# A change to a kernel

A Trainium2 kernel in Tile. Each change is traced through the code before it is run; then its result is given, and at the end why.

## The reference

~~~python
import numpy as np
import jax
import jax.numpy as jnp
def _softmax(x, axis=-1):
    return jax.nn.softmax(x, axis=axis)
def _gelu(x):
    return jax.nn.gelu(x, approximate=True)
def _silu(x):
    return jax.nn.silu(x)
def _sigmoid(x):
    return jax.nn.sigmoid(x)
def _layernorm(x, axis=-1, eps=1e-5):
    m = jnp.mean(x, axis=axis, keepdims=True)
    v = jnp.var(x, axis=axis, keepdims=True)
    return (x - m) / jnp.sqrt(v + eps)
def _scatter_add(tgt, idx, src, axis=0):
    return tgt.at[idx].add(src)
def _segment_sum(src, seg, n):
    return jax.ops.segment_sum(src, seg, n)
kernel_name = 'mk_adj_preln_d2_adj_256_2c36fb'
def setup_inputs(seed: int = 0):
    np.random.seed(seed)
    _w = jnp.asarray
    def _rec_inputs():
        import jax
        import jax.numpy as jnp
        _gk = jax.random.key(seed)
        x = -0.0005207 + 1.001 * jax.random.normal(jax.random.fold_in(_gk, 1), (16, 1024, 256), jnp.float32)
        _a = jax.random.bernoulli(jax.random.fold_in(_gk, 2), 0.015625, (16, 1024, 1024))
        _a = jnp.logical_or(_a, jnp.swapaxes(_a, -1, -2))
        _a = jnp.logical_or(_a, jnp.eye(1024, dtype=bool))
        adj = _a.astype(jnp.int32)
        return x, adj
    x, adj = _rec_inputs()
    def _L0_gnn_setup():
        import jax, jax.numpy as jnp
        import numpy as np
        B, N, D, H = (4, 2048, 256, 8)
        HD = D // H
        DFF = 4 * D
        EPS = 1e-05
        def layer_norm(x, gamma, beta):
            mu = jnp.mean(x, axis=-1, keepdims=True)
            var = jnp.mean(jnp.square(x - mu), axis=-1, keepdims=True)
            return (x - mu) * jax.lax.rsqrt(var + EPS) * gamma + beta
        key = jax.random.key(seed)
        ks = jax.random.split(key, 10)
        x = jax.random.normal(ks[0], (B, N, D), dtype=jnp.float32)
        adj = jax.random.randint(ks[1], (B, N, N), 0, 2).astype(jnp.int32)
        idx = jnp.arange(N)
        adj = adj.at[:, idx, idx].set(1)
        gamma1 = 1.0 + 0.02 * jax.random.normal(ks[2], (D,), dtype=jnp.float32)
        beta1 = 0.02 * jax.random.normal(ks[3], (D,), dtype=jnp.float32)
        gamma2 = 1.0 + 0.02 * jax.random.normal(ks[4], (D,), dtype=jnp.float32)
        beta2 = 0.02 * jax.random.normal(ks[5], (D,), dtype=jnp.float32)
        W1 = 0.02 * jax.random.normal(ks[6], (D, DFF), dtype=jnp.float32)
        b1 = 0.01 * jax.random.normal(ks[7], (DFF,), dtype=jnp.float32)
        W2 = 0.02 * jax.random.normal(ks[8], (DFF, D), dtype=jnp.float32)
        b2 = 0.01 * jax.random.normal(ks[9], (D,), dtype=jnp.float32)
        return {'x': x, 'adj_matrix': adj, 'gamma1': gamma1, 'beta1': beta1, 'gamma2': gamma2, 'beta2': beta2, 'W1': W1, 'b1': b1, 'W2': W2, 'b2': b2}
    _L0_gnn_all = _L0_gnn_setup()
    _L0_gnn_in = {k: v for k, v in _L0_gnn_all.items() if k in ('gamma1', 'beta1', 'gamma2', 'beta2', 'W1', 'b1', 'W2', 'b2', )}
    del _L0_gnn_all
    def _L1_gnn_setup():
        import jax, jax.numpy as jnp
        import numpy as np
        B, N, F_IN, F_OUT = (1, 8192, 256, 256)
        ALPHA = 0.2
        NEG_INF = -9000000000000000.0
        key = jax.random.key(seed)
        ks = jax.random.split(key, 8)
        feat = jax.random.normal(ks[0], (B, N, F_IN), dtype=jnp.float32)
        adj = jax.random.randint(ks[1], (B, N, N), 0, 2, dtype=jnp.int32)
        s = 1.414 * (6.0 / (F_IN + F_OUT)) ** 0.5
        W = jax.random.uniform(ks[2], (F_IN, F_OUT), minval=-s, maxval=s, dtype=jnp.float32)
        a_1 = jax.random.normal(ks[3], (F_OUT, 1), dtype=jnp.float32) * 0.1
        a_2 = jax.random.normal(ks[4], (F_OUT, 1), dtype=jnp.float32) * 0.1
        a_12 = jax.random.normal(ks[5], (F_OUT, F_OUT), dtype=jnp.float32) * (1.0 / F_OUT ** 0.5)
        W_1 = jax.random.uniform(ks[6], (F_IN, F_OUT), minval=-s, maxval=s, dtype=jnp.float32)
        W_2 = jax.random.uniform(ks[7], (F_IN, F_OUT), minval=-s, maxval=s, dtype=jnp.float32)
        return {'feat': feat, 'adj': adj, 'W': W, 'a_1': a_1, 'a_2': a_2, 'a_12': a_12, 'W_1': W_1, 'W_2': W_2}
    _L1_gnn_all = _L1_gnn_setup()
    _L1_gnn_in = {k: v for k, v in _L1_gnn_all.items() if k in ('W', 'a_1', 'a_2', 'a_12', 'W_1', 'W_2', )}
    del _L1_gnn_all
    return {
        "x": x,
        "adj": adj,
        "L0_gnn_gamma1": _L0_gnn_in["gamma1"],
        "L0_gnn_beta1": _L0_gnn_in["beta1"],
        "L0_gnn_gamma2": _L0_gnn_in["gamma2"],
        "L0_gnn_beta2": _L0_gnn_in["beta2"],
        "L0_gnn_W1": _L0_gnn_in["W1"],
        "L0_gnn_b1": _L0_gnn_in["b1"],
        "L0_gnn_W2": _L0_gnn_in["W2"],
        "L0_gnn_b2": _L0_gnn_in["b2"],
        "L1_gnn_W": _L1_gnn_in["W"],
        "L1_gnn_a_1": _L1_gnn_in["a_1"],
        "L1_gnn_a_2": _L1_gnn_in["a_2"],
        "L1_gnn_a_12": _L1_gnn_in["a_12"],
        "L1_gnn_W_1": _L1_gnn_in["W_1"],
        "L1_gnn_W_2": _L1_gnn_in["W_2"],
    }
def reference(x, adj, L0_gnn_gamma1, L0_gnn_beta1, L0_gnn_gamma2, L0_gnn_beta2, L0_gnn_W1, L0_gnn_b1, L0_gnn_W2, L0_gnn_b2, L1_gnn_W, L1_gnn_a_1, L1_gnn_a_2, L1_gnn_a_12, L1_gnn_W_1, L1_gnn_W_2):
    import jax
    import jax.numpy as jnp
    def _L0_gnn_ref(x, adj_matrix, gamma1, beta1, gamma2, beta2, W1, b1, W2, b2):
        import jax, jax.numpy as jnp
        import numpy as np
        B, N, D, H = (4, 2048, 256, 8)
        HD = D // H
        DFF = 4 * D
        EPS = 1e-05
        def layer_norm(x, gamma, beta):
            mu = jnp.mean(x, axis=-1, keepdims=True)
            var = jnp.mean(jnp.square(x - mu), axis=-1, keepdims=True)
            return (x - mu) * jax.lax.rsqrt(var + EPS) * gamma + beta
        b_, n_, d_ = x.shape
        normed = layer_norm(x, gamma1, beta1)
        qkv = normed.reshape(b_, n_, H, HD).transpose(0, 2, 1, 3)
        scale = 1.0 / jnp.sqrt(jnp.asarray(HD, dtype=x.dtype))
        scores = jnp.einsum('bhqd,bhkd->bhqk', qkv, qkv) * scale
        mask = adj_matrix[:, None, :, :] > 0
        masked = jnp.where(mask, scores, -jnp.inf)
        attn = jax.nn.softmax(masked, axis=-1)
        out = jnp.einsum('bhqk,bhkd->bhqd', attn, qkv)
        out = out.transpose(0, 2, 1, 3).reshape(b_, n_, d_)
        x = x + out
        y = layer_norm(x, gamma2, beta2)
        mlp = jax.nn.gelu(y @ W1 + b1, approximate=False) @ W2 + b2
        return x + mlp
    def _L1_gnn_ref(feat, adj, W, a_1, a_2, a_12, W_1, W_2):
        import jax, jax.numpy as jnp
        import numpy as np
        B, N, F_IN, F_OUT = (1, 8192, 256, 256)
        ALPHA = 0.2
        NEG_INF = -9000000000000000.0
        h = jnp.matmul(feat, W)
        Ax = jnp.matmul(h, a_1)
        Ay = jnp.matmul(h, a_2)
        A_xy = jnp.matmul(jnp.matmul(h, a_12), jnp.swapaxes(h, 1, 2))
        logits = jnp.swapaxes(Ax, 1, 2) + Ay + A_xy
        e = jax.nn.leaky_relu(logits, negative_slope=ALPHA)
        e = jnp.where(adj > 0, e, NEG_INF)
        attention = jax.nn.softmax(e, axis=-1)
        h_prime = jnp.matmul(attention, feat)
        h_out = jnp.matmul(feat, W_1) + jnp.matmul(h_prime, W_2)
        return jax.nn.elu(h_out)
    h = jnp.maximum(_layernorm(x, axis=-1), 0.0)
    x = x + _L0_gnn_ref(h, adj, L0_gnn_gamma1, L0_gnn_beta1, L0_gnn_gamma2, L0_gnn_beta2, L0_gnn_W1, L0_gnn_b1, L0_gnn_W2, L0_gnn_b2)
    h = jnp.maximum(_layernorm(x, axis=-1), 0.0)
    x = x + _L1_gnn_ref(h, adj, L1_gnn_W, L1_gnn_a_1, L1_gnn_a_2, L1_gnn_a_12, L1_gnn_W_1, L1_gnn_W_2)
    return x
~~~

## The kernel

This version passes the check below. Parts that the changes do not touch are left out, as marked.

~~~python
import math
from contextlib import ExitStack
import concourse.bass as bass
import concourse.tile as tile
from concourse import mybir
from concourse.masks import make_identity
from concourse._compat import with_exitstack
F32 = mybir.dt.float32
BF16 = mybir.dt.bfloat16
I32 = mybir.dt.int32
AF = mybir.ActivationFunctionType
ALU = mybir.AluOpType
P = 128
EPS = 1e-5
NEG = -(2.0**53)
ALPHA = 0.2
@with_exitstack
def general_path(
    ctx: ExitStack,
    tc: tile.TileContext,
    x: bass.AP,
    adj: bass.AP,
# ... lines 23 to 37 left out
):
    nc = tc.nc
    B, N, D = x.shape
    DFF = W1.shape[1]
    H, HD = 8, D // 8
    SLOT = 64
    NT = N // P
    NPAIR = H // 2
    DC = D // P
    FC = DFF // P
    QW = 512
    NQH = N // QW
    TPH = QW // P
    SCALE = 1.0 / math.sqrt(HD)
    const = ctx.enter_context(tc.tile_pool(name="const", bufs=1))
    xp = ctx.enter_context(tc.tile_pool(name="xp", bufs=2))
    adjp = ctx.enter_context(tc.tile_pool(name="adjp", bufs=2))
    mqp = ctx.enter_context(tc.tile_pool(name="mqp", bufs=NT + 2))
    mkp = ctx.enter_context(tc.tile_pool(name="mkp", bufs=NT))
    bigp = ctx.enter_context(tc.tile_pool(name="bigp", bufs=3))
    midp = ctx.enter_context(tc.tile_pool(name="midp", bufs=5))
    rowp = ctx.enter_context(tc.tile_pool(name="rowp", bufs=5))
    tmpp = ctx.enter_context(tc.tile_pool(name="tmpp", bufs=2))
    smallp = ctx.enter_context(tc.tile_pool(name="smallp", bufs=3))
    psc = ctx.enter_context(tc.tile_pool(name="psc", bufs=3, space=bass.MemoryType.PSUM))
    psm = ctx.enter_context(tc.tile_pool(name="psm", bufs=2, space=bass.MemoryType.PSUM))
    def sc_tile(name):
        return psc.tile([P, 2, QW], F32, tag="sc", name=name)
    def ps_tile(shape, name, dtype=F32):
        return psm.tile(shape, dtype, tag="ps", name=name)
    def load_x():
        xt = xp.tile([P, NT, D], F32, tag="x", name=f"x_{b}")
        nc.sync.dma_start(xt, x[bass.ds(bi, 1)].rearrange("o (t p) d -> p (o t) d", p=P))
        return xt
    def load_mask(t):
        a = adjp.tile([P, N], I32, tag="adj", name=f"adj_{b}_{t}")
        nc.sync.dma_start(a, adj[bass.ds(bi, 1), t * P : (t + 1) * P, :].rearrange("o p k -> p (o k)"))
        m = mqp.tile([P, N], BF16, tag="mq", name=f"mq_{b}_{t}")
        nc.vector.tensor_scalar(m, a, 0.0, NEG, op0=ALU.is_le, op1=ALU.mult)
        return m
    ident = const.tile([P, P], F32, name="ident")
    make_identity(nc, ident)
    identb = const.tile([P, P], BF16, name="identb")
    nc.vector.tensor_copy(identb, ident)
    mhalf = const.tile([P, NT], F32, name="mhalf")
    nc.gpsimd.memset(mhalf, -0.5)
    def broadcast_row(src, name):
        t = const.tile([P, D], F32, name=name)
        nc.scalar.dma_start(t, bass.AP(tensor=src.tensor, offset=src.offset, ap=[[0, P], [1, D]]))
        return t
    def columns(src, n, name):
        t = const.tile([P, n], F32, name=name)
        nc.scalar.dma_start(t, bass.AP(tensor=src.tensor, offset=src.offset, ap=[[1, P], [P, n]]))
        return t
    def weight(src, name):
        k, n = src.shape
        t = const.tile([P, k // P, n], F32, name=name)
        nc.scalar.dma_start(t, src.rearrange("(c p) n -> p c n", p=P))
        return t
# ... lines 97 to 105 left out
    w2 = weight(W2, "w2")
# ... lines 107 to 110 left out
    def norm_stats(src, nt, name):
        st = smallp.tile([P, nt, nc.vector.BN_STATS_DIM], F32, tag="st", name=f"st_{name}")
        mv = smallp.tile([P, nt, nc.vector.BN_AGGR_DIM], F32, tag="mv", name=f"mv_{name}")
        for t in range(nt):
            nc.vector.bn_stats(st[:, t, :], src[:, t, :])
            nc.vector.bn_aggr(mv[:, t, :], st[:, t, :])
        ve = smallp.tile([P, nt], F32, tag="ve", name=f"ve_{name}")
        nc.vector.tensor_scalar_add(ve, mv[:, :, 1], EPS)
        rs = smallp.tile([P, nt], F32, tag="rs", name=f"rs_{name}")
        nc.gpsimd.tensor_tensor(rs, ve, mhalf[:, :nt], op=ALU.pow)
        return mv, rs
    def normalize(dst, src, mv, rs, t):
        nc.vector.tensor_scalar(
            dst, src, mv[:, t, 0:1], rs[:, t : t + 1], op0=ALU.subtract, op1=ALU.mult
        )
    b = 0
    with tc.For_i(0, B, 1) as bi:
# ... lines 128 to 130 left out
        h = midp.tile([P, NT, D], F32, tag="mid", name=f"h_{b}")
# ... lines 132 to 134 left out
        va = bigp.tile([P, NT, H, SLOT], F32, tag="big", name=f"va_{b}")
# ... lines 136 to 138 left out
        kT = bigp.tile([P, NPAIR, N], F32, tag="big", name=f"kT_{b}")
        for t in range(NT):
            nrm = tmpp.tile([P, D], F32, tag="w1", bufs=4, name=f"nrm_{b}_{t}")
# ... lines 142 to 154 left out
        qT = bigp.tile([P, NPAIR, N], F32, tag="big", name=f"qT_{b}")
        for t in range(NT):
            mx = smallp.tile([P, H], F32, tag="mx", name=f"mx_{b}_{t}")
# ... lines 158 to 181 left out
            bad = smallp.tile([P, H], F32, tag="bad", name=f"bad_{b}_{t}")
            nc.vector.tensor_scalar(bad, mx, 1.0e23, 0.0, op0=ALU.mult, op1=ALU.mult)
            qa = tmpp.tile([P, H, SLOT], F32, tag="w2", name=f"qa_{b}_{t}")
# ... lines 185 to 193 left out
        for kt in range(NT):
# ... lines 195 to 197 left out
            m = mkp.tile([P, N], BF16, tag="mk", name=f"mk_{b}_{kt}")
            nc.scalar.copy(m, pt.rearrange("p t q -> p (t q)"))
            mk.append(m)
        def scores(pr, qh, kt):
            sc = sc_tile(f"s2_{b}_{pr}_{qh}_{kt}")
            qs = slice(qh * QW, (qh + 1) * QW)
            for j in range(2):
                nc.tensor.matmul(sc[:, j, :], identb, mk[kt][:, qs], start=True, stop=False)
            for j in range(2):
                r = j * SLOT
                nc.tensor.matmul(
                    sc[:, j, :],
                    kT[r : r + HD + 1, pr, kt * P : (kt + 1) * P],
                    qT[r : r + HD + 1, pr, qs],
                    start=False,
                    stop=True,
                )
            e = rowp.tile([P, 2, QW], F32, tag="row", name=f"e_{b}_{pr}_{qh}_{kt}")
            nc.scalar.activation(e, sc, AF.Exp, scale=SCALE)
            return e
        o_ps = {}
        def weigh(pr, qh, kt, e):
            if kt == 0:
                o_ps[pr, qh] = ps_tile([P, QW], f"o_{b}_{pr}_{qh}")
            o = o_ps[pr, qh]
            for j in range(2):
                nc.tensor.matmul(
                    o[j * SLOT : (j + 1) * SLOT, :],
                    va[:, kt, 2 * pr + j, :],
                    e[:, j, :],
                    start=(kt == 0),
                    stop=(kt == NT - 1),
                )
            if kt < NT - 1:
                return
            os = tmpp.tile([P, QW], F32, tag="w2", name=f"os_{b}_{pr}_{qh}")
            nc.vector.tensor_copy(os, o)
            pt = ps_tile([P, TPH, 2, SLOT], f"pto_{b}_{pr}_{qh}")
            for t in range(TPH):
                nc.tensor.transpose(
                    pt[:, t].rearrange("p j s -> p (j s)"), os[:, t * P : (t + 1) * P], ident
                )
            rl = smallp.tile([P, TPH, 2], F32, tag="rl", name=f"rl_{b}_{pr}_{qh}")
            nc.vector.reciprocal(rl, pt[:, :, :, HD])
            ot = tmpp.tile([P, TPH, 2, HD], F32, tag="w1", bufs=4, name=f"ot_{b}_{pr}_{qh}")
            nc.vector.tensor_mul(
                ot, pt[:, :, :, :HD], rl.unsqueeze(3).to_broadcast([P, TPH, 2, HD])
            )
            hs = h[:, qh * TPH : (qh + 1) * TPH, pr * 2 * HD : (pr + 1) * 2 * HD]
            nc.gpsimd.tensor_add(hs, hs, ot.rearrange("p t j d -> p t (j d)"))
        units = [(pr, qh, kt) for pr in range(NPAIR) for qh in range(NQH) for kt in range(NT)]
        before = None
# ... lines 250 to 256 left out
        for qh in range(NQH):
            y = rowp.tile([P, TPH, D], F32, tag="row", name=f"y_{b}_{qh}")
            yT = midp.tile([P, DC, QW], F32, tag="mid", name=f"yT_{b}_{qh}")
# ... lines 260 to 276 left out
            hid = bigp.tile([P, FC, QW], F32, tag="big", name=f"hid_{b}_{qh}")
# ... lines 278 to 291 left out
            for t in range(TPH):
                po = ps_tile([P, D], f"po_{b}_{qh}_{t}")
                for f in range(FC):
                    nc.tensor.matmul(
                        po,
                        hid[:, f, t * P : (t + 1) * P],
                        w2[:, f, :],
                        start=(f == 0),
                        stop=(f == FC - 1),
# ... lines 301 to 304 left out
        fT = midp.tile([P, DC, N], F32, tag="mid", name=f"fT_{b}")
        for qh in range(NQH):
            ft = rowp.tile([P, TPH, D], F32, tag="row", name=f"ft_{b}_{qh}")
            for t in range(TPH):
                normalize(ft[:, t, :], xt[:, qh * TPH + t, :], mv, rs, qh * TPH + t)
            for dc in range(DC):
                pt = ps_tile([P, TPH, P], f"ptf_{b}_{qh}_{dc}")
                for t in range(TPH):
                    nc.tensor.transpose(pt[:, t, :], ft[:, t, dc * P : (dc + 1) * P], ident)
# ... lines 314 to 316 left out
        hT = midp.tile([P, DC, N], F32, tag="mid", name=f"hT_{b}")
        tT = midp.tile([P, DC, N], F32, tag="mid", name=f"tT_{b}")
        def project(dst, wt, src, name, bias=None):
            for oc in range(DC):
                pp = sc_tile(f"{name}_{b}_{oc}")
                for dc in range(DC):
                    for qh in range(NQH):
                        nc.tensor.matmul(
                            pp[:, qh, :],
                            wt[:, dc, oc * P : (oc + 1) * P],
                            src[:, dc, qh * QW : (qh + 1) * QW],
                            start=(dc == 0),
                            stop=(dc == DC - 1),
                        )
                pf = pp.rearrange("p c q -> p (c q)")
                if bias is None:
                    nc.scalar.copy(dst[:, oc, :], pf)
                else:
                    nc.vector.tensor_scalar_add(dst[:, oc, :], pf, bias[:, oc : oc + 1])
        project(hT, wl, fT, "phT")
        project(tT, wa, hT, "ptT", a1c)
        pay = ps_tile([P, NT], f"pay_{b}")
        for t in range(NT):
            for dc in range(DC):
# ... lines 341 to 347 left out
        ay = smallp.tile([P, NT], F32, tag="ay", name=f"ay_{b}")
        nc.vector.tensor_copy(ay, pay)
        gw = midp.tile([P, NT, D], F32, tag="mid", name=f"gw_{b}")
        for t0 in range(0, NT, 2):
            pg = ps_tile([P, 2, D], f"pg_{b}_{t0}")
            for t in range(t0, t0 + 2):
                for dc in range(DC):
# ... lines 355 to 362 left out
        def logits(t):
# ... lines 364 to 373 left out
            e = rowp.tile([P, N], F32, tag="row", name=f"e1_{b}_{t}")
# ... lines 375 to 377 left out
            m1 = smallp.tile([P, 3], F32, tag="m1", name=f"m1_{b}_{t}")
            nc.vector.tensor_tensor_reduce(
                e, e, mq[t], 1.0, -3.0e38, op0=ALU.add, op1=ALU.max, accum_out=m1[:, 0:1]
            )
            nc.vector.scalar_tensor_tensor(e, e, ALPHA, e, op0=ALU.mult, op1=ALU.max)
# ... lines 383 to 386 left out
            l1 = smallp.tile([P, 2], F32, tag="l1", name=f"l1_{b}_{t}")
            nc.scalar.activation(e, e, AF.Exp, bias=m1[:, 2:3], accum_out=l1[:, 0:1])
            nc.vector.reciprocal(l1[:, 1:2], l1[:, 0:1])
            return e, l1
        def attend(t, e, l1):
            pt = sc_tile(f"ptp_{b}_{t}").rearrange("p c (k q) -> p (c k) q", q=P)
            for kt in range(NT):
                nc.tensor.transpose(pt[:, kt, :], e[:, kt * P : (kt + 1) * P], ident)
            pT = rowp.tile([P, NT, P], F32, tag="row", name=f"pT_{b}_{t}")
            nc.scalar.copy(pT[:, : NT // 2], pt[:, : NT // 2])
            nc.vector.tensor_copy(pT[:, NT // 2 :], pt[:, NT // 2 :])
            pf = ps_tile([P, D], f"pf_{b}_{t}")
            for dc in range(DC):
                nc.tensor.matmul(
# ... lines 401 to 406 left out
            z = tmpp.tile([P, D], F32, tag="w1", bufs=4, name=f"z_{b}_{t}")
            nc.scalar.copy(z, pf)
            pa = ps_tile([P, D], f"pa_{b}_{t}")
            for kt in range(NT):
                nc.tensor.matmul(
                    pa, pT[:, kt, :], gw[:, kt, :], start=(kt == 0), stop=(kt == NT - 1)
                )
            nc.vector.scalar_tensor_tensor(z, pa, l1[:, 1:2], z, op0=ALU.mult, op1=ALU.add)
            en = tmpp.tile([P, D], F32, tag="w1", bufs=4, name=f"en_{b}_{t}")
            nc.vector.tensor_scalar_min(en, z, 0.0)
            nc.scalar.activation(en, en, AF.Exp)
            nc.vector.tensor_scalar_add(en, en, -1.0)
            nc.vector.scalar_tensor_tensor(z, z, 0.0, en, op0=ALU.max, op1=ALU.add)
            nc.gpsimd.tensor_add(z, z, xt[:, t, :])
            nc.sync.dma_start(out[bass.ds(bi, 1), t * P : (t + 1) * P, :].rearrange("o p d -> p (o d)"), z)
        before = None
        for t in range(NT):
# ... lines 424 to 449 left out
):
    nc = tc.nc
    B, N, D = x.shape
    DFF = W1.shape[1]
    H, HD = 8, D // 8
    GH = 4
    NG = H // GH
    NT = N // P
    DC = D // P
    FC = DFF // P
    QW = 512
    NQH = N // QW
    TPH = QW // P
    CW = 256
    NCH = N // CW
    TPC = CW // P
    SCALE = 1.0 / math.sqrt(HD)
    pool = lambda name, bufs, **kw: ctx.enter_context(tc.tile_pool(name=name, bufs=bufs, **kw))
    const = pool("const", 1)
    xap = pool("xap", 2)
    xbp = pool("xbp", NT + 2)
    adjp = pool("adjp", 2)
    mqp = pool("mqp", 2)
    mkp = pool("mkp", 2)
    hp = pool("hp", 2)
    vp = pool("vp", 2)
    midp = pool("midp", 3)
    ep = pool("ep", 4)
    lp1 = pool("lp1", 2)
    tmpp = pool("tmpp", 2)
    smallp = pool("smallp", 3)
    psc = pool("psc", 1, space=bass.MemoryType.PSUM)
    pso = pool("pso", 1, space=bass.MemoryType.PSUM)
    psm = pool("psm", 2, space=bass.MemoryType.PSUM)
    def ps_tile(shape, name, dtype=F32):
        return psm.tile(shape, dtype, tag="ps", name=name)
    def load_mask(b, t, tag, bufs):
        m = mqp.tile([P, N], BF16, tag=tag, bufs=bufs, name=f"{tag}_{b}_{t}")
        for c in range(0, N, QW):
            a = adjp.tile([P, QW], I32, tag="adj", name=f"adj_{tag}_{b}_{t}_{c}")
            nc.sync.dma_start(a, adj[b, t * P : (t + 1) * P, c : c + QW])
            nc.vector.tensor_scalar(m[:, c : c + QW], a, 0.0, NEG, op0=ALU.is_le, op1=ALU.mult)
        return m
    ident = const.tile([P, P], F32, name="ident")
    make_identity(nc, ident)
    identb = const.tile([P, P], BF16, name="identb")
    nc.vector.tensor_copy(identb, ident)
    ones = const.tile([P, HD], F32, name="ones")
    nc.gpsimd.memset(ones, 1.0)
    mhalf = const.tile([P, NT], F32, name="mhalf")
    nc.gpsimd.memset(mhalf, -0.5)
    def broadcast_row(src, name):
        t = const.tile([P, D], F32, name=name)
        nc.scalar.dma_start(t, bass.AP(tensor=src.tensor, offset=src.offset, ap=[[0, P], [1, D]]))
        return t
    def columns(src, n, name):
        t = const.tile([P, n], F32, name=name)
        nc.scalar.dma_start(t, bass.AP(tensor=src.tensor, offset=src.offset, ap=[[1, P], [P, n]]))
        return t
    def weight(src, name, pad=0):
        k, n = src.shape
        t = const.tile([P, k // P, n + pad], F32, name=name)
        nc.scalar.dma_start(t[:, :, :n], src.rearrange("(c p) n -> p c n", p=P))
        return t
    g1 = broadcast_row(gamma1, "g1")
    be1 = broadcast_row(beta1, "be1")
# ... lines 516 to 521 left out
    w1 = weight(W1, "w1")
    w2 = weight(W2, "w2")
    wo1 = weight(W_1, "wo1")
    wo2 = weight(W_2, "wo2", pad=2)
    wm = const.tile([P, DC, D], F32, name="wm")
    w_a1 = const.tile([P, DC], F32, name="w_a1")
    def staged(src, name):
        t = ep.tile([P, DC, D], F32, tag="e", name=name)
        nc.scalar.dma_start(t, src.rearrange("(c p) n -> p c n", p=P))
        return t
    def transposed(src, name):
        dst = ep.tile([P, DC, D], F32, tag="e", name=name)
        for oc in range(DC):
            pt = ps_tile([P, DC, P], f"p_{name}_{oc}")
            for ic in range(DC):
                nc.tensor.transpose(pt[:, ic, :], src[:, ic, oc * P : (oc + 1) * P], ident)
            nc.vector.tensor_copy(dst[:, oc, :], pt.rearrange("p c q -> p (c q)"))
        return dst
    def product(dst, lhs, rhs, n, name):
        for oc in range(DC):
            pp = ps_tile([P, n], f"p_{name}_{oc}")
            for kc in range(DC):
                nc.tensor.matmul(
                    pp,
                    lhs[:, kc, oc * P : (oc + 1) * P],
                    rhs[:, kc, :n],
                    start=(kc == 0),
                    stop=(kc == DC - 1),
                )
            nc.vector.tensor_copy(dst[:, oc, :], pp)
    wT = transposed(staged(W, "wl"), "wT")
    waT = transposed(staged(a_12, "wa"), "waT")
    wb = ep.tile([P, DC, D], F32, tag="e", name="wb")
# ... lines 555 to 557 left out
    product(wo2[:, :, D : D + 1], wT, a2c.unsqueeze(2), 1, "w_a2")
    nc.gpsimd.memset(wo2[:, :, D + 1 : D + 2], 0.0)
    def norm_stats(srcs, name):
        nt = len(srcs)
        st = smallp.tile([P, nt, nc.vector.BN_STATS_DIM], F32, tag="st", name=f"st_{name}")
        mv = smallp.tile([P, nt, nc.vector.BN_AGGR_DIM], F32, tag="mv", name=f"mv_{name}")
        for t in range(nt):
            nc.vector.bn_stats(st[:, t, :], srcs[t])
            nc.vector.bn_aggr(mv[:, t, :], st[:, t, :])
        ve = smallp.tile([P, nt], F32, tag="ve", name=f"ve_{name}")
        nc.vector.tensor_scalar_add(ve, mv[:, :, 1], EPS)
        rs = smallp.tile([P, nt], F32, tag="rs", name=f"rs_{name}")
        nc.gpsimd.tensor_tensor(rs, ve, mhalf[:, :nt], op=ALU.pow)
        return mv, rs
    def normalize(dst, src, mv, rs, t):
        nc.vector.tensor_scalar(
            dst, src, mv[:, t, 0:1], rs[:, t : t + 1], op0=ALU.subtract, op1=ALU.mult
        )
    hs = {}
    def prologue(b, st):
        h = hs[b] = hp.tile([P, NT, D], F32, tag="h", name=f"h_{b}")
        for t0 in range(0, NT, TPC):
            xa = xap.tile([P, TPC, D], F32, tag="xa", name=f"xa_{b}_{t0}")
# ... lines 581 to 589 left out
        va = st["va"] = vp.tile([P, NT, D], F32, tag="va", name=f"va_{b}")
        kT = st["kT"] = vp.tile([P, NG, N], F32, tag="kT", name=f"kT_{b}")
        for t0 in range(0, NT, TPC):
            mv, rs = norm_stats([h[:, t0 + i, :] for i in range(TPC)], f"b{b}_{t0}")
            for i in range(TPC):
                t = t0 + i
                nrm = tmpp.tile([P, D], F32, tag="w1", bufs=4, name=f"nrm_{b}_{t}")
                normalize(nrm, h[:, t, :], mv, rs, i)
                nc.gpsimd.tensor_mul(nrm, nrm, g1)
                nc.gpsimd.tensor_add(va[:, t, :], nrm, be1)
            yield
            for i in range(TPC):
                t = t0 + i
                pt = ps_tile([P, NG, P], f"ptk_{b}_{t}")
                for g in range(NG):
                    nc.tensor.transpose(pt[:, g, :], va[:, t, g * P : (g + 1) * P], ident)
                nc.scalar.copy(kT[:, :, t * P : (t + 1) * P], pt)
            yield
    def turn_masks(b, qh, st):
        m = st[qh] = mkp.tile([P, NT, QW], BF16, tag="mk", name=f"mk_{b}_{qh}")
        ahead = load_mask(b, qh * TPH, "mqa", 2)
        for t in range(TPH):
            mq, ahead = ahead, None
            if t + 1 < TPH:
                ahead = load_mask(b, qh * TPH + t + 1, "mqa", 2)
            yield
            pt = ps_tile([P, NT, P], f"ptm_{b}_{qh}_{t}", BF16)
            for kt in range(NT):
                nc.tensor.transpose(pt[:, kt, :], mq[:, kt * P : (kt + 1) * P], identb)
            nc.scalar.copy(m[:, :, t * P : (t + 1) * P], pt)
    scored, summed = [], []
    def finish(b, qh, g, cs):
        h = hs[b]
        pts = []
        for n, c in cs:
            pt = ps_tile([P, TPH, P], f"pt{n}_{b}_{g}_{qh}")
            for t in range(TPH):
                nc.tensor.transpose(pt[:, t, :], c[:, t * P : (t + 1) * P], ident)
            pts.append(pt.rearrange("p t (j d) -> p t j d", d=HD))
        rl = smallp.tile([P, TPH, GH], F32, tag="rl", name=f"rl_{b}_{g}_{qh}")
        nc.vector.reciprocal(rl, pts[0][:, :, :, 0])
        ot = tmpp.tile([P, TPH, GH, HD], F32, tag="w2", bufs=3, name=f"ot_{b}_{g}_{qh}")
        nc.vector.tensor_mul(ot, pts[1], rl.unsqueeze(3).to_broadcast([P, TPH, GH, HD]))
        ho = h[:, qh * TPH : (qh + 1) * TPH, g * P : (g + 1) * P]
        nc.gpsimd.tensor_add(ho, ho, ot.rearrange("p t j d -> p t (j d)"))
    def attention(b, st):
        va, kT = st["va"], st["kT"]
        def scores(qh, g, kt):
            qs = slice(qh * QW, (qh + 1) * QW)
            sc = psc.tile([P, GH, QW], F32, tag="sc", name=f"s_{b}_{g}_{qh}_{kt}")
            for j in range(GH):
                r = slice(j * HD, (j + 1) * HD)
                nc.tensor.matmul(
                    sc[:, j, :],
                    kT[r, g, kt * P : (kt + 1) * P],
                    kT[r, g, qs],
                    start=True,
                    stop=True,
                )
            mb = st[qh][:, kt, :].unsqueeze(1).to_broadcast([P, 2, QW])
            es = []
            for i in range(2):
                e = ep.tile([P, 2, QW], F32, tag="e", name=f"e_{b}_{g}_{qh}_{kt}_{i}")
                nc.vector.tensor_tensor(e, sc[:, 2 * i : 2 * i + 2, :], mb, op=ALU.add)
                nc.scalar.activation(e, e, AF.Exp, scale=SCALE)
                es.append(e)
            return es
        acc = {}
        def weigh(qh, g, kt, es):
            if kt == 0:
                acc[g, qh] = [
                    pso.tile([P, QW], F32, tag=n, name=f"{n}_{b}_{g}_{qh}") for n in ("o", "den")
                ]
            o, den = acc[g, qh]
            for dst, lhs in (
                (o, [va[:, kt, (g * GH + j) * HD : (g * GH + j + 1) * HD] for j in range(GH)]),
                (den, [ones] * GH),
            ):
                for j in range(GH):
                    nc.tensor.matmul(
                        dst[j * HD : (j + 1) * HD, :],
                        lhs[j],
                        es[j // 2][:, j % 2, :],
                        start=(kt == 0),
                        stop=(kt == NT - 1),
                    )
            if kt < NT - 1:
                return
            cs = []
            for src, n in ((den, "ds"), (o, "os")):
                c = tmpp.tile([P, QW], F32, tag="w2", bufs=3, name=f"{n}_{b}_{g}_{qh}")
                (nc.vector.tensor_copy if n == "os" else nc.scalar.copy)(c, src)
                cs.append((n, c))
            summed.append((b, qh, g, cs))
        units = [(qh, g, kt) for qh in range(NQH) for g in range(NG) for kt in range(NT)]
        for u in units:
            es = scores(*u)
            while summed:
                finish(*summed.pop())
            while scored:
                f, args = scored.pop()
                f(*args)
            scored.append((weigh, (*u, es)))
            yield
    def close_attention():
        while scored:
            f, args = scored.pop()
            f(*args)
        yield
        while summed:
            finish(*summed.pop())
    def rest(b, tail):
        h = hs[b]
        xt = []
        for t in range(NT):
            xt.append(xbp.tile([P, D], F32, tag="xb", name=f"xb_{b}_{t}"))
            nc.sync.dma_start(xt[t], x[b, t * P : (t + 1) * P, :])
        def prepare(c):
            ts = range(c * TPC, (c + 1) * TPC)
            mv, rs = norm_stats([h[:, t, :] for t in ts], f"c{b}_{c}")
            y = tmpp.tile([P, TPC, D], F32, tag="y", name=f"y_{b}_{c}")
            for i, t in enumerate(ts):
                normalize(y[:, i, :], h[:, t, :], mv, rs, i)
                nc.gpsimd.tensor_add(h[:, t, :], h[:, t, :], b2r)
                nc.gpsimd.tensor_add(xt[t], xt[t], h[:, t, :])
            return y
        def turn(c, y):
            yT = tmpp.tile([P, DC, CW], F32, tag="yT", name=f"yT_{b}_{c}")
            pt = ps_tile([P, DC, CW], f"pty_{b}_{c}")
            for dc in range(DC):
                for i in range(TPC):
                    nc.tensor.transpose(
                        pt[:, dc, i * P : (i + 1) * P], y[:, i, dc * P : (dc + 1) * P], ident
                    )
            for dc in range(DC):
                nc.vector.tensor_scalar(
                    yT[:, dc, :],
                    pt[:, dc, :],
                    g2[:, dc : dc + 1],
                    be2[:, dc : dc + 1],
                    op0=ALU.mult,
                    op1=ALU.add,
                )
            return yT
        def expand(c, yT):
            hid = midp.tile([P, FC, CW], F32, tag="mid", name=f"hid_{b}_{c}")
            for f0 in range(0, FC, 2):
                ph = ps_tile([P, 2, CW], f"ph_{b}_{c}_{f0}")
                for i in range(2):
                    for dc in range(DC):
                        nc.tensor.matmul(
                            ph[:, i, :],
                            w1[:, dc, (f0 + i) * P : (f0 + i + 1) * P],
                            yT[:, dc, :],
                            start=(dc == 0),
                            stop=(dc == DC - 1),
                        )
                nc.vector.tensor_tensor(
                    hid[:, f0 : f0 + 2, :],
                    ph,
                    b1c[:, f0 : f0 + 2].unsqueeze(2).to_broadcast([P, 2, CW]),
                    op=ALU.add,
                )
                yield 1.75, True
            nc.scalar.activation(hid, hid, AF.Gelu)
            return hid
        def contract(c, hid):
            for i in range(TPC):
                t = c * TPC + i
                po = ps_tile([P, D], f"po_{b}_{t}")
                for f in range(FC):
                    nc.tensor.matmul(
                        po,
                        hid[:, f, i * P : (i + 1) * P],
                        w2[:, f, :],
                        start=(f == 0),
                        stop=(f == FC - 1),
                    )
                nc.vector.tensor_add(xt[t], po, xt[t])
                yield 3.5, True
        def prepare1(c):
            mv, rs = norm_stats(xt[c * TPC : (c + 1) * TPC], f"d{b}_{c}")
            ft = tmpp.tile([P, TPC, D], F32, tag="y", name=f"ft_{b}_{c}")
            for i in range(TPC):
                normalize(ft[:, i, :], xt[c * TPC + i], mv, rs, i)
            return ft
        def turn1(c, ft, fT):
            pt = ps_tile([P, DC, CW], f"ptf_{b}_{c}")
            for i in range(TPC):
                for dc in range(DC):
                    nc.tensor.transpose(
                        pt[:, dc, i * P : (i + 1) * P], ft[:, i, dc * P : (dc + 1) * P], ident
                    )
            nc.scalar.activation(fT[:, :, c * CW : (c + 1) * CW], pt, AF.Relu)
        def project(qh, fT, tT):
            for oc in range(DC):
                pp = ps_tile([P, QW], f"ptT_{b}_{oc}_{qh}")
                for dc in range(DC):
                    nc.tensor.matmul(
# ... lines 789 to 799 left out
                )
                yield 1.75, True
        def values(t, fT, gw):
            pg = ps_tile([P, D + 2], f"pg_{b}_{t}")
            for dc in range(DC):
                nc.tensor.matmul(
                    pg,
                    fT[:, dc, t * P : (t + 1) * P],
                    wo2[:, dc, :],
                    start=(dc == 0),
                    stop=(dc == DC - 1),
                )
            nc.scalar.copy(gw[:, t, :], pg)
            return 0.9, t % 2 == 1
        def logits(t, c, e):
            lg = ps_tile([P, QW], f"lg_{b}_{t}_{c}")
            for dc in range(DC):
                nc.tensor.matmul(
# ... lines 818 to 826 left out
        def soften(t, e, mq):
            m1 = smallp.tile([P, 3], F32, tag="m1", name=f"m1_{b}_{t}")
            nc.vector.tensor_tensor_reduce(
                e, e, mq, 1.0, -3.0e38, op0=ALU.add, op1=ALU.max, accum_out=m1[:, 0:1]
            )
            nc.vector.scalar_tensor_tensor(e, e, ALPHA, e, op0=ALU.mult, op1=ALU.max)
# ... lines 833 to 836 left out
            l1 = smallp.tile([P, 2], F32, tag="l1", name=f"l1_{b}_{t}")
            nc.scalar.activation(e, e, AF.Exp, bias=m1[:, 2:3], accum_out=l1[:, 0:1])
            nc.vector.reciprocal(l1[:, 1:2], l1[:, 0:1])
            return l1
        def turn_weights(t, e, half):
            pt = ps_tile([P, TPH, P], f"ptp_{b}_{t}_{half}")
            for i in range(TPH):
                k = half * TPH + i
                nc.tensor.transpose(pt[:, i, :], e[:, k * P : (k + 1) * P], ident)
            pT = lp1.tile([P, TPH, P], F32, tag="pT", bufs=3, name=f"pT_{b}_{t}_{half}")
            nc.scalar.copy(pT, pt)
            return pT
        def attend(t, pTs, l1):
            z = tmpp.tile([P, D], F32, tag="w1", bufs=4, name=f"z_{b}_{t}")
            pf = ps_tile([P, D], f"pf_{b}_{t}")
            for dc in range(DC):
                nc.tensor.matmul(
# ... lines 854 to 858 left out
                )
            nc.scalar.copy(z, pf)
            pa = ps_tile([P, D], f"pa_{b}_{t}")
            for kt in range(NT):
                nc.tensor.matmul(
# ... lines 864 to 868 left out
                )
            nc.vector.scalar_tensor_tensor(z, pa, l1[:, 1:2], z, op0=ALU.mult, op1=ALU.add)
            en = tmpp.tile([P, D], F32, tag="w1", bufs=4, name=f"en_{b}_{t}")
            nc.vector.tensor_scalar_min(en, z, 0.0)
            nc.scalar.activation(en, en, AF.Exp)
            nc.vector.tensor_scalar_add(en, en, -1.0)
            nc.vector.scalar_tensor_tensor(z, z, 0.0, en, op0=ALU.max, op1=ALU.add)
            nc.gpsimd.tensor_add(z, z, xt[t])
            nc.sync.dma_start(out[b, t * P : (t + 1) * P, :], z)
        y = {0: prepare(0), 1: prepare(1)}
        yield 0.0, True
        yT = {0: turn(0, y[0])}
        yield 0.5, True
        hid = {0: (yield from expand(0, yT[0]))}
        y[2] = prepare(2)
        yT[1] = turn(1, y[1])
        yield 0.5, True
        yield from tail()
        hid[1] = yield from expand(1, yT[1])
        y[3] = prepare(3)
        yT[2] = turn(2, y[2])
        yield 0.5, True
        yield from contract(0, hid[0])
        hid[2] = yield from expand(2, yT[2])
        yT[3] = turn(3, y[3])
        yield 0.5, True
        yield from contract(1, hid[1])
        ft = {0: prepare1(0)}
        hid[3] = yield from expand(3, yT[3])
        ft[1] = prepare1(1)
        yield from contract(2, hid[2])
        fT = midp.tile([P, DC, N], F32, tag="mid", name=f"fT_{b}")
        turn1(0, ft[0], fT)
        yield 0.5, False
        turn1(1, ft[1], fT)
        yield 0.5, True
        ft[2] = prepare1(2)
        yield from contract(3, hid[3])
        tT = midp.tile([P, DC, N], F32, tag="mid", name=f"tT_{b}")
        gw = midp.tile([P, NT, D + 2], F32, tag="gw", bufs=1, name=f"gw_{b}")
        ft[3] = prepare1(3)
        yield from project(0, fT, tT)
        turn1(2, ft[2], fT)
        yield 0.5, True
        for t in range(NT // 2):
            yield values(t, fT, gw)
        turn1(3, ft[3], fT)
        yield 0.5, True
        for t in range(NT // 2, NT - 2):
            yield values(t, fT, gw)
        yield from project(1, fT, tT)
        for t in range(NT - 2, NT):
            yield values(t, fT, gw)
        mq = load_mask(b, 0, "mqb", 3)
        before = None
        for t in range(NT):
            ahead = load_mask(b, t + 1, "mqb", 3) if t + 1 < NT else None
            e = lp1.tile([P, N], F32, tag="e1", name=f"e1_{b}_{t}")
            for c in range(NQH):
# ... lines 928 to 930 left out
            if before is not None:
                pTs = [turn_weights(before[0], before[1], i) for i in range(2)]
                yield 0.9, True
                attend(before[0], pTs, before[2])
                yield 4.4, True
            else:
                yield 0.0, True
            before = (t, e, l1)
            mq = ahead
        def tail():
            pTs = [turn_weights(before[0], before[1], i) for i in range(2)]
            yield 0.9, True
            attend(before[0], pTs, before[2])
            yield 4.4, True
        return tail
    B_US = 151.0
    def spread(pieces, n, start, end):
        yield start
        for i, _ in enumerate(pieces):
            yield start + (end - start) * (i + 1) / n
    states = [{} for _ in range(B + 1)]
    def stream_a():
        for b in range(B):
            yield from spread(attention(b, states[b]), 32, b, b + 1)
        yield from spread(close_attention(), 2, B, B + 0.05)
    def stream_b():
        tail = lambda: iter(())
        for b in range(B):
            done = 0.0
            place = b + 0.95
            yield place
            pieces = rest(b, tail)
            while True:
                try:
                    us, others = next(pieces)
                except StopIteration as end:
                    tail = end.value
                    break
                done += us
                if others:
                    place = b + 1 + done / B_US
                yield place
        for _ in tail():
            yield B + 1
    def stream_c():
        for b in range(B):
            yield from spread(prologue(b, states[b]), 12, b - 0.6, b - 0.05)
    def stream_m():
        for b in range(B):
            for qh in range(NQH):
                yield from spread(turn_masks(b, qh, states[b]), 4, b + 0.5 * qh - 0.4, b + 0.5 * qh - 0.03)
    streams = [stream_a(), stream_b(), stream_c(), stream_m()]
    places = [next(s, None) for s in streams]
    while any(p is not None for p in places):
        i = min((p, i) for i, p in enumerate(places) if p is not None)[1]
        places[i] = next(streams[i], None)
    last = None
    for i in nc.cur_bb.bb.instructions:
        if i.engine == mybir.EngineType.PE:
            if last is not None:
                tc.add_manual_dep(
# ... lines 992 to 999 left out
BOUND = 72.0
def kernel_body(tc, x, adj, gamma1, beta1, *rest):
    nc = tc.nc
    D = x.shape[2]
    with tc.tile_pool(name="bound", bufs=1) as pool:
        r = pool.tile([1, 2, D], F32, name="bound_rows")
        for i, src in enumerate((gamma1, beta1)):
            nc.sync.dma_start(
                r[:, i, :], bass.AP(tensor=src.tensor, offset=src.offset, ap=[[0, 1], [1, D]])
            )
        m = pool.tile([1, 2], F32, name="bound_max")
        nc.vector.tensor_reduce(
            m, r, axis=mybir.AxisListType.X, op=ALU.max, apply_absolute_value=True
        )
        s = pool.tile([1, 1], F32, name="bound_sum")
        nc.vector.tensor_scalar_mul(s, m[:, 1:2], math.sqrt(32.0))
        nc.vector.scalar_tensor_tensor(s, m[:, 0:1], 16.0, s, op0=ALU.mult, op1=ALU.add)
        flag = pool.tile([1, 1], I32, name="bounded")
        nc.vector.tensor_scalar(
# ... lines 1019 to 1025 left out
_INS = [
# ... lines 1027 to 1030 left out
def kernel(**inputs):
    import numpy as _np
    import concourse.bacc as _bacc
    import concourse.tile as _tile
    from concourse import mybir as _mybir
    from concourse.bass_utils import run_bass_kernel_spmd as _run
    nc = _bacc.Bacc("TRN2", target_bir_lowering=False, num_devices=1)
    arrays, args = {}, []
    for name in _INS:
        a = _np.ascontiguousarray(inputs[name])
        arrays[f"in_{name}_dram"] = a
        args.append(nc.dram_tensor(f"in_{name}_dram", a.shape, _mybir.dt.from_np(a.dtype), kind="ExternalInput").ap())
    shape = inputs["x"].shape
    args.append(nc.dram_tensor("out_0_dram", shape, _mybir.dt.float32, kind="ExternalOutput").ap())
    with _tile.TileContext(nc) as tc:
        kernel_body(tc, *args)
    r = _run(nc, [arrays], core_ids=[0])
    return r.results[0]["out_0_dram"]
~~~

## The check

Each version is built for the chip and then run in the instruction-level simulator with its race detector on. The run must end, and the outputs must be finite and agree with the reference within bounds. A version can fail by a data race, a semaphore race, a deadlock, NaN or inf, wrong values, a read of memory that it has not written, or a refusal by the build. The simulator fills memory that was never written with NaN and refuses most reads of bytes that still belong to an earlier tile. Tile gives a tile its slot at its first write; tiles of one tag take their slots in the order in which the code first writes them, while other ready work may be reordered; a deadlock over slots is found when the kernel is built.

## Change 1, to the kernel above

~~~diff
--- before.py
+++ after.py
@@ -475,12 +475,13 @@
     vp = pool("vp", 2)
     midp = pool("midp", 3)
     ep = pool("ep", 4)
+    accp = pool("accp", 1)
     lp1 = pool("lp1", 2)
     tmpp = pool("tmpp", 2)
     smallp = pool("smallp", 3)
     psc = pool("psc", 1, space=bass.MemoryType.PSUM)
     pso = pool("pso", 1, space=bass.MemoryType.PSUM)
-    psm = pool("psm", 2, space=bass.MemoryType.PSUM)
+    psm = pool("psm", 3, space=bass.MemoryType.PSUM)
     def ps_tile(shape, name, dtype=F32):
         return psm.tile(shape, dtype, tag="ps", name=name)
     def load_mask(b, t, tag, bufs):
@@ -617,11 +618,20 @@
             for kt in range(NT):
                 nc.tensor.transpose(pt[:, kt, :], mq[:, kt * P : (kt + 1) * P], identb)
             nc.scalar.copy(m[:, :, t * P : (t + 1) * P], pt)
-    scored, summed = [], []
-    def finish(b, qh, g, cs):
+    scored, weighed, totalled = [], [], []
+    def total(b, qh, g, os, acc):
+        den = ps_tile([P, QW], f"den_{b}_{g}_{qh}")
+        for j in range(GH):
+            nc.tensor.matmul(
+                den[j * HD : (j + 1) * HD, :], ones, acc[j // 2][:, j % 2, :], start=True, stop=True
+            )
+        ds = tmpp.tile([P, QW], F32, tag="w2", bufs=3, name=f"ds_{b}_{g}_{qh}")
+        nc.scalar.copy(ds, den)
+        totalled.append((b, qh, g, ds, os))
+    def finish(b, qh, g, ds, os):
         h = hs[b]
         pts = []
-        for n, c in cs:
+        for n, c in (("ds", ds), ("os", os)):
             pt = ps_tile([P, TPH, P], f"pt{n}_{b}_{g}_{qh}")
             for t in range(TPH):
                 nc.tensor.transpose(pt[:, t, :], c[:, t * P : (t + 1) * P], ident)
@@ -657,47 +667,48 @@
         acc = {}
         def weigh(qh, g, kt, es):
             if kt == 0:
-                acc[g, qh] = [
-                    pso.tile([P, QW], F32, tag=n, name=f"{n}_{b}_{g}_{qh}") for n in ("o", "den")
+                acc[g, qh] = pso.tile([P, QW], F32, tag="o", name=f"o_{b}_{g}_{qh}")
+            o = acc[g, qh]
+            for j in range(GH):
+                nc.tensor.matmul(
+                    o[j * HD : (j + 1) * HD, :],
+                    va[:, kt, (g * GH + j) * HD : (g * GH + j + 1) * HD],
+                    es[j // 2][:, j % 2, :],
+                    start=(kt == 0),
+                    stop=(kt == NT - 1),
+                )
+            if kt == NT - 1:
+                c = tmpp.tile([P, QW], F32, tag="w2", bufs=3, name=f"os_{b}_{g}_{qh}")
+                nc.vector.tensor_copy(c, o)
+                weighed.append((b, qh, g, c, sums.pop((g, qh))))
+        sums = {}
+        def add_up(qh, g, kt, es):
+            if kt == 0:
+                sums[g, qh] = [
+                    accp.tile([P, 2, QW], F32, tag=f"acc{i}", name=f"acc_{b}_{g}_{qh}_{i}")
+                    for i in range(2)
                 ]
-            o, den = acc[g, qh]
-            for dst, lhs in (
-                (o, [va[:, kt, (g * GH + j) * HD : (g * GH + j + 1) * HD] for j in range(GH)]),
-                (den, [ones] * GH),
-            ):
-                for j in range(GH):
-                    nc.tensor.matmul(
-                        dst[j * HD : (j + 1) * HD, :],
-                        lhs[j],
-                        es[j // 2][:, j % 2, :],
-                        start=(kt == 0),
-                        stop=(kt == NT - 1),
-                    )
-            if kt < NT - 1:
-                return
-            cs = []
-            for src, n in ((den, "ds"), (o, "os")):
-                c = tmpp.tile([P, QW], F32, tag="w2", bufs=3, name=f"{n}_{b}_{g}_{qh}")
-                (nc.vector.tensor_copy if n == "os" else nc.scalar.copy)(c, src)
-                cs.append((n, c))
-            summed.append((b, qh, g, cs))
+            for e, a in zip(es, sums[g, qh]):
+                nc.gpsimd.dma_start(a, e, accum_op=ALU.bypass if kt == 0 else ALU.add)
         units = [(qh, g, kt) for qh in range(NQH) for g in range(NG) for kt in range(NT)]
         for u in units:
             es = scores(*u)
-            while summed:
-                finish(*summed.pop())
-            while scored:
-                f, args = scored.pop()
-                f(*args)
+            go_on()
             scored.append((weigh, (*u, es)))
+            add_up(*u, es)
             yield
-    def close_attention():
-        while scored:
+    def go_on():
+        if totalled:
+            finish(*totalled.pop())
+        if weighed:
+            total(*weighed.pop())
+        if scored:
             f, args = scored.pop()
             f(*args)
-        yield
-        while summed:
-            finish(*summed.pop())
+    def close_attention():
+        for _ in range(3):
+            go_on()
+            yield
     def rest(b, tail):
         h = hs[b]
         xt = []
@@ -880,10 +891,10 @@
         yT = {0: turn(0, y[0])}
         yield 0.5, True
         hid = {0: (yield from expand(0, yT[0]))}
-        y[2] = prepare(2)
         yT[1] = turn(1, y[1])
         yield 0.5, True
         yield from tail()
+        y[2] = prepare(2)
         hid[1] = yield from expand(1, yT[1])
         y[3] = prepare(3)
         yT[2] = turn(2, y[2])
@@ -952,7 +963,7 @@
     def stream_a():
         for b in range(B):
             yield from spread(attention(b, states[b]), 32, b, b + 1)
-        yield from spread(close_attention(), 2, B, B + 0.05)
+        yield from spread(close_attention(), 3, B, B + 0.05)
     def stream_b():
         tail = lambda: iter(())
         for b in range(B):
~~~

### Trace

1. The hunks in order.
- H1: new SBUF pool `accp` (bufs 1); `psm` goes from 2 to 3 PSUM slots of tag "ps".
- H2: new lists `weighed`, `totalled`; new `total` with `den` in "ps" and `ds` in "w2" (bufs 3); `finish` takes `ds, os`.
- H3: `weigh` keeps only `o` in `pso`; `add_up` allocates tags "acc0", "acc1", each [128, 2, 512] F32, and fills them by `nc.gpsimd.dma_start(a, e, accum_op=...)`; `go_on` replaces the two while loops; `close_attention` runs three trips.
- H4: `y[2] = prepare(2)` moves behind `tail()`; tag "y" (bufs 2).
- H5: `spread` count for `close_attention` goes from 2 to 3.

2. PSUM banks. `sc` is 4 × 512 × 4 B = 8 KiB, 4 banks. `pso` had "o" and "den", now "o" alone: 1 bank. "ps" tiles are at most 2 KiB, `den` exactly 2 KiB: 3 banks. The total is 4 + 1 + 3 = 8, against 4 + 2 + 2 = 8 before. It fits.

3. SBUF per partition, in bytes. `accp` adds 2 × 4096 = 8192.
- const, `w_a1` not counted: ident 512, identb 256, ones 128, mhalf 32, g1, be1, b2r 3072, w1 8192, w2 8192, wo1 2048, wo2 2064, wm 2048: 26544. Column tiles in lines 516 to 521 are left out.
- xap 4096; xbp 10 × 1024 = 10240; adjp 4096.
- mqp: "mqa" 4096, "mqb" 6144. mkp 16384; hp 16384; vp 16384 + 16384.
- midp: "mid" 24576, "gw" 8256. ep 16384.
- lp1: "e1" 8192, "pT" 6144.
- tmpp: "w1" 4096, "w2" 6144, "y" 4096, "yT" 4096.
- smallp: st 144, mv 48, ve, rs, m1, l1 about 96, rl 192: about 480, about 860 if small tiles are padded.

Running sum: 26544, 44976, 55216, 104368, 137200, 153584, 167920, 186352, about 187100. With `accp`: about 195300. The Trainium skill, page "SBUF — State Buffer", gives about 208 KiB usable. Some 17 KiB stay free for the unseen tiles. Whether `general_path`'s pools are live at the same time is decided in lines of `kernel_body` that are left out.

4. The schedule, unit n = 0..31 per batch, group = n // 8. Unit n issues `scores(n)`, then `go_on` (finish, total, weigh(n−1)), then `add_up(n)`.
- Unit 0: nothing pending; bypass DMAs write acc of group 0.
- Units 1 to 7: weigh(0..6); add DMAs. Unit 7 issues the last add.
- Unit 8: weigh(7) copies `os` and pops `sums` of group 0, filled since unit 0, so the key exists. Then `add_up(8)` has kt == 0: it allocates new "acc0", "acc1" tiles and issues their first write.
- Unit 9: `total(group 0)` reads the old acc, then weigh(8).
- Unit 10: `finish(group 0)`.
- Last: close trip 1 runs weigh(31), trip 2 `total`, trip 3 `finish`. Three trips match H5.

Each list holds at most one entry, so `if` in place of `while` loses nothing.

5. Does the single acc slot close a cycle? The new acc is first written in unit 8, while the old one is read in unit 9, later in code order. The new write needs the slot, so it follows `total(group 0)`. What the den matmuls of `total` need: the add DMAs of unit 7, and a "ps" slot. On PE the code order is scores(8), weigh(7), scores(9), den matmuls, weigh(8); the closing loop appears to chain PE instructions in that order (its arguments, lines 992 on, are left out).
- scores(9) needs `sc` released by the two `tensor_tensor` of unit 8, which need two "e" slots.
- Its own evacuation needs two more "e" slots. With bufs 4, e(9) takes the slots of e(7), released by weigh(7) and the add DMAs of unit 7. Neither depends on the new acc.
- The den matmuls depend on no e(9) at all. They run, the slot is released, the bypass DMA of unit 8 runs, e(8) is released after weigh(8), and e(10) proceeds.

On PE and the "e" tag no cycle forms.

6. The same question on the Pool queue, where the blocked DMA sits. Tile places an instruction once its slot is free and may move other ready work ahead, so the DMA does not hold up Pool work by code position. Is there Pool work written between add_up(8) and `total` that PE needs before the den matmuls? Between units 8 and 9 it is at most the `pow` in `norm_stats`; at later handovers pieces of `prologue` and `rest` interleave: `tensor_mul(nrm, nrm, g1)`, the `pow` in `norm_stats`, `tensor_add(z, z, xt[t])`. None reads acc or e, so each is ready independently of the DMA. The "ps" slot for `den`: earlier "ps" tiles are evacuated by DVE or ACT into tags "w1", "y", "yT", "mid", "pT", "mk", none waiting on acc. The cycle stays open.

7. Batch boundary. Unit 0 of batch b+1 sits at place b+1 in stream 0 and runs weigh(31) of batch b; unit 1 runs `total`, unit 2 `finish`, issued at place b+1+2/32 = b+1.0625. `rest(b)` starts at b+0.95 with `prepare(0)`, `prepare(1)`, tiles 0 to 3 (qh 0), finished at units 10 and 18. `prepare(2)` reads tiles 4, 5, which need the last `finish`. Places in `rest`: after `turn(0)` 0.5/151; `expand` four times 1.75 gives 7.5; `turn(1)` gives 8.0, place b+1.053.
- b ≥ 1: `tail()` runs at 1.053, yields 8.9 (1.0589), then 13.3 (1.088). `prepare(2)` is issued at 1.088, after 1.0625. The move in H4 is what makes this hold: 7.5/151 = 1.0497 would be early.
- b = 0: the tail is empty, `tail = lambda: iter(())`. `prepare(2)` is issued at place 1.053.

8. Step 7 assumed unit k is issued at b + k/32. Test with `spread`: it yields `start` = b, and resuming runs piece 0, then yields b+1/32. So unit 0 runs at b, unit 1 at b+1/32, unit 2 at b+2/32. The last yield of batch 0 is 1.0; resuming yields `start` 1.0 again, then unit 0. The assumption holds. For batch 0, `finish(0, qh=1, g=1)` is issued at 1.0625 and `prepare(2)` of batch 0 at 1 + 8.0/151 = 1.05298, earlier. The same piece continues into `expand(1)`.

9. Consequence for batch 0. `prepare(2)` runs `norm_stats` on `h[:, 4:6, :]` before `tensor_add(ho, ho, ot...)` adds heads 4 to 7 into columns 128 to 255. Tile orders by code order, so the accesses are ordered and `h` was written by `prologue`: no race, no unwritten read. `y` and `xt[4]`, `xt[5]` (through `tensor_add(xt[t], xt[t], h[:, t, :])`) lack the attention output in half their columns. That term is a weighted mean of layer-normed values, of order 1 with the strong diagonal score. `prepare(3)` follows `expand(1)`'s yields, resumed at 15.0/151 = 1.099, and is correct. Rows 512 to 767 of batch 0 are wrong directly, and layer 1 spreads the error over the batch. In the passing version the finish came in unit 1, at 1.031, before 1.0497. For b = 15, close trips run at 16, 16.017, 16.033: early enough.

10. The DMAs. The Trainium skill, page "DMA: Bandwidth & Descriptors", allows accumulation only from GpSimd and warns that an accumulate must await the earlier DMA's semaphore. Both operands are SBUF F32; each DMA writes the same tile, a write-after-write dependency that Tile tracks. kt == 0 writes every byte by bypass first.

11. Values in `total`: `ones` [128, 32] against acc sums over keys and partitions, each head in its own quadrant with `start=True`; same denominator as before. "w2": os, ds, ot are three live tiles in 3 slots; the previous group's are released by unit 10.

12. Weighing. The early `prepare(2)` of batch 0 is certain on every schedule, provided the bounded path runs (flag lines left out). Possible earlier faults: a build deadlock over the acc slot, open by steps 5 and 6, or refusal of the accumulating DMA. The forecast is finite but wrong values in batch 0.

Verdict before the run: it gives wrong values (chance of passing: 6 in 100).

### Result

The version gave wrong values.

~~~text
output 0 (16, 1024, 256): relative error 4.453e-02 (under 2e-2 is asked for); farthest at (0, 636, 213): 5.820425987243652 for 12.55746078491211
~~~

## Trying a fix

Steps 8 and 9 found it: index 636 lies in tile 4 (rows 512 to 639) of batch 0, column 213 among the late columns 128 to 255. The empty first `tail` leaves `prepare(2)` at 1.053, before the last `finish` at 1.0625. Batch 0 needs the tail's spacing.

~~~diff
--- before.py
+++ after.py
@@ -966,5 +966,5 @@
         yield from spread(close_attention(), 3, B, B + 0.05)
     def stream_b():
-        tail = lambda: iter(())
+        tail = lambda: iter([(0.9, True), (4.4, True)])
         for b in range(B):
             done = 0.0
~~~

The two empty pieces carry the costs a real tail yields, so batch 0 resumes `prepare(2)` at 1 + 13.3/151 = 1.088, behind `finish` at 1.0625, exactly as later batches do. No tile, byte or bank is added, and later batches keep their places. What remains is a changed interleaving of batch 0 with batch 1, or a smaller value fault hidden behind this one; both look unlikely. Chance of passing: 91 in 100.

The patched version passed the check.

The run confirms that batch 0's `prepare(2)` came too early; the patched version was not run on a chip. The patch cures the fault: the reader now follows the last `finish`, as in later batches. It moves batch 0's later `rest` pieces back by 5.3/151 of a place, and the order still rests on those costs. Calling `prepare(2)` behind `expand(1)`, at 1 + 15.0/151 = 1.099, would be another place to mend.

## Why change 1 failed

The rule comes from the code: the `places` loop issues the piece with the smallest place, and Tile orders accesses to `h` as issued. Tile therefore keeps a reader that is issued too early ahead of its producer. Before the change, a `finish` one unit sooner protected these lines even with an empty tail. A chip would compute the same wrong values, since the program itself reads `h` too early (not run).

The trace in hindsight. Steps 7 to 9 decided it.

Step 3 is false. The running sum "104368" drops one 16384: 55216 + 4 × 16384 = 120752. The total is about 203500 B, and 211700 B with `accp`, not "about 195300". "Some 17 KiB stay free" should be about 1.1 KiB of about 208 KiB. Step 4's "Unit 0: nothing pending" holds for batch 0 alone: in later batches unit 0 runs weigh(31) of the batch before, as step 7 says.

The runs settle that the kernel fits, that the single `accp` slot closes no cycle, and that the build accepts the accumulating DMA. The error's position points to the bounded path having run. The passing run of the patched version shows no second fault behind the early `prepare(2)`.

Steps 3, 5 and 12 rested on left-out lines; the `st` and `mv` sizes in step 3 were guessed. Step 6's list of tags is wrong: no printed line evacuates a "ps" tile into "y", which `normalize` writes from SBUF, and the list omits, among others, "w2", "rl", "kT", "gw" and "xb"; its conclusion that no cycle closes held.

To carry over. When a change delays a producer or moves a reader earlier in a kernel whose generators are interleaved by computed places, recompute the places of producer and reader for the first batch, a middle one and the last. An empty first-trip stub such as `iter(())` can shift the reader earlier.
